# A change to a kernel

A Trainium2 kernel in raw Bass. Each change is traced through the code before it is run; then its result is given, and at the end why.

## The inputs

The reference program's inputs, by name, type and shape:

~~~text
dense_ctx: float32 [1024, 16]
ids: int32 [1024, 39]
tbl_0: float32 [12500, 16]
tbl_1: float32 [125000, 16]
tbl_2: float32 [1250, 16]
tbl_3: float32 [1250, 16]
tbl_4: float32 [125000, 16]
tbl_5: float32 [1250, 16]
tbl_6: float32 [1000, 16]
tbl_7: float32 [12500, 16]
tbl_8: float32 [12500, 16]
tbl_9: float32 [1000, 16]
tbl_10: float32 [1250, 16]
tbl_11: float32 [12500, 16]
tbl_12: float32 [1250, 16]
tbl_13: float32 [12500, 16]
tbl_14: float32 [125000, 16]
tbl_15: float32 [1250, 16]
tbl_16: float32 [12500, 16]
tbl_17: float32 [12500, 16]
tbl_18: float32 [1000, 16]
tbl_19: float32 [1000, 16]
tbl_20: float32 [1000, 16]
tbl_21: float32 [125000, 16]
tbl_22: float32 [1250, 16]
tbl_23: float32 [1000, 16]
tbl_24: float32 [12500, 16]
tbl_25: float32 [125000, 16]
tbl_26: float32 [1000, 16]
tbl_27: float32 [12500, 16]
tbl_28: float32 [125000, 16]
tbl_29: float32 [1250, 16]
tbl_30: float32 [1250, 16]
tbl_31: float32 [125000, 16]
tbl_32: float32 [1000, 16]
tbl_33: float32 [12500, 16]
tbl_34: float32 [125000, 16]
tbl_35: float32 [1250, 16]
tbl_36: float32 [1250, 16]
tbl_37: float32 [1000, 16]
tbl_38: float32 [1000, 16]
W_top1: float32 [272, 512]
b_top1: float32 [512]
W_top2: float32 [512, 256]
b_top2: float32 [256]
W_top3: float32 [256, 1]
L0_rec_w0: float32 [39, 39, 128]
L0_rec_w1: float32 [39, 64, 128]
L0_rec_w2: float32 [39, 64, 128]
L0_rec_b0: float32 [128]
L0_rec_b1: float32 [128]
L0_rec_b2: float32 [128]
~~~

## The kernel

This version passes the check below.

~~~python
from contextlib import ExitStack
import numpy as np
import concourse.bass as bass
from concourse import mybir
BATCH, FIELDS, DIM, DENSE = 1024, 39, 16, 16
SIZE = 128
HALF = SIZE // 2
HID1, HID2 = 512, 256
ST = 128
SAMPLE_TILES = BATCH // ST
COLS = 512
CT = ST * DIM // COLS
COLUMN_TILES = SAMPLE_TILES * CT
PARTS = 3
STACK = PARTS * FIELDS
DISTANCES = (FIELDS - 1) // 2
PAIR_BLOCKS = 3
PAIR_ROWS = PAIR_BLOCKS * FIELDS
PAIR_CHUNKS = -(-(DISTANCES + 1) // PAIR_BLOCKS)
PAIR_TAIL = (DISTANCES + 1 - PAIR_BLOCKS * (PAIR_CHUNKS - 1)) * FIELDS
ROWS = FIELDS * HALF
CHUNKS = -(-ROWS // 128)
TAIL = ROWS - 128 * (CHUNKS - 1)
GROUP = 4
GROUPS = CHUNKS // GROUP
SPLIT = {1: (1, 2, 3, 4), 2: (1, 2, 3)}
WHOLE = {la: tuple(g for g in range(GROUPS) if g not in SPLIT[la]) for la in (1, 2)}
GPSIMD_LOW = (2, 1)
LOW_BY_VECTOR = {la: tuple(g for g in SPLIT[la] if (la, g) != GPSIMD_LOW) for la in (1, 2)}
PAIR_GROUPS = ((0, 4), (4, PAIR_CHUNKS))
BC_ITEMS = CHUNKS // 2
RING = 4
SPLIT_RING = 2
WORK = [(la, g) for la in (1, 2) for g in range(GROUPS)]
SPLIT_WORK = [x for x in WORK if x[1] in SPLIT[x[0]]]
PER_TILE = {0: len(PAIR_GROUPS), 1: GROUPS, 2: GROUPS}
FIRST_ITEMS = -(-PAIR_CHUNKS // 2)
GATHERS = FIELDS // (CT - 1)
EARLY = 30
assert CT * len(WORK) % RING == 0 and CT * len(SPLIT_WORK) % SPLIT_RING == 0
def buffer_of(work, ring, k, what):
    return (len(work) * k + work.index(what)) % ring
def user_before(work, ring, k, what):
    tile, n = divmod(len(work) * k + work.index(what) - ring, len(work))
    return tile, work[n]
def selections():
    out = [("parts", 0, 0), ("left", 0, 0)] + [("right", 0, i) for i in range(FIRST_ITEMS)]
    out += [("rows", 0, i) for i in range(BC_ITEMS)] + [("left", 1, 0), ("parts", 0, 1)]
    for j in range(COLUMN_TILES):
        here = [("left", j + 2, 0)] + [("rows", j + 1, i) for i in range(BC_ITEMS)]
        out += [x for x in here if 0 <= x[1] < COLUMN_TILES]
        if j > 0 and j % 2 and j // CT + 1 < SAMPLE_TILES:
            out.append(("parts", j // CT + 1, j % CT // 2))
    return out
SELECTIONS = selections()
def build(nc, dense, ids, tables, w0_fwd, w0_rev, w1, w2, w_top1, w_top2, columns, select, select_right, identity, out):
    f32, f32r, bf16, i32 = mybir.dt.float32, mybir.dt.float32r, mybir.dt.bfloat16, mybir.dt.int32
    ACT, ALU = mybir.ActivationFunctionType, mybir.AluOpType
    with ExitStack() as ctx:
        def sb(name, shape, dt=f32):
            return ctx.enter_context(nc.sbuf_tensor(name, shape, dt))
        def ps(name, shape):
            return ctx.enter_context(nc.psum_tensor(name, shape, f32))
        def sem(name):
            return ctx.enter_context(nc.semaphore(name))
        select_sb = sb("select_sb", [STACK, 1 + CHUNKS, 128], bf16)
        identity_sb = sb("identity_sb", [128, 128], bf16)
        w0_sb = sb("w0_sb", [PAIR_ROWS, PAIR_CHUNKS, SIZE])
        w_whole = {la: sb(f"w{la}_whole", [128, len(WHOLE[la]) * GROUP, SIZE]) for la in (1, 2)}
        w_high = {la: sb(f"w{la}_high", [128, len(SPLIT[la]) * GROUP, SIZE], f32r) for la in (1, 2)}
        w_low = {la: sb(f"w{la}_low", [128, len(SPLIT[la]) * GROUP, SIZE], f32r) for la in (1, 2)}
        columns_sb = sb("columns_sb", [128, 3 + HID1 // 128 + 2 * (HID2 // 128)])
        bias_sb = columns_sb[:, 0:3]
        bias_top1_sb = columns_sb[:, 3:3 + HID1 // 128]
        bias_top2_sb = columns_sb[:, 3 + HID1 // 128:3 + HID1 // 128 + HID2 // 128]
        top3_sb = columns_sb[:, 3 + HID1 // 128 + HID2 // 128:]
        top1_sb = sb("top1_sb", [128, 2, HID1])
        top1_dense_sb = sb("top1_dense_sb", [DENSE, HID1])
        top2_sb = sb("top2_sb", [128, HID1 // 128, HID2])
        index_sb = sb("index_sb", [ST, FIELDS], i32)
        rows_sb = sb("rows_sb", [ST, FIELDS, DIM])
        rest_sb = sb("rest_sb", [ST, DIM, FIELDS])
        parts_sb = sb("parts_sb", [ST, DIM, PARTS, FIELDS], bf16)
        stacked = sb("stacked", [STACK, CT, COLS], bf16)
        pair_ops = sb("pair_ops", [128, 1 + PAIR_CHUNKS, COLS])
        x0_rows = sb("x0_rows", [128, CHUNKS, COLS])
        products = sb("products", [128, RING, GROUP, COLS])
        prod_high = sb("prod_high", [128, SPLIT_RING, GROUP, COLS], f32r)
        prod_low = sb("prod_low", [128, SPLIT_RING, GROUP, COLS], f32r)
        direct01 = sb("direct01", [128, 2, COLS])
        direct2 = sb("direct2", [128, 2, COLS])
        running = sb("running", [128, 2, ST])
        features = sb("features", [128, 2, ST])
        dense_sb = sb("dense_sb", [DENSE, ST])
        hidden1 = sb("hidden1", [128, HID1 // 128, ST])
        hidden2 = sb("hidden2", [128, HID2 // 128, ST])
        y_sb = sb("y_sb", [1, BATCH])
        z_ps = ps("z_ps", [128, 3, COLS])
        sel_ps = ps("sel_ps", [128, 2, 2, COLS])
        top_ps = ps("top_ps", [128, COLS])
        s_index = sem("index_loaded")
        s_const = sem("consts_loaded")
        s_w0 = sem("w0_loaded")
        s_wstage = sem("split_weights_loaded")
        s_wwhole = sem("whole_weights_loaded")
        s_top = sem("top_weights_loaded")
        s_bias = sem("biases_loaded")
        s_dense = sem("dense_loaded")
        s_stored = sem("y_stored")
        s_gathered_first = [sem("first_rows_gathered"), sem("rest_of_first_rows_gathered")]
        s_gathered = sem("rows_gathered")
        s_part_early = sem("early_parts_ready")
        s_rest_early = sem("early_rests_ready")
        s_part = sem("parts_ready")
        s_rest = sem("rests_ready")
        s_transposed = sem("parts_transposed")
        s_stacked = sem("stacked_ready")
        s_left_made = sem("left_side_selected")
        s_left = sem("left_side_ready")
        s_bc_made = sem("x0_rows_selected")
        s_bc_ready = sem("x0_rows_ready")
        s_first_made = sem("first_right_sides_selected")
        s_first = sem("first_products_ready")
        s_right = [sem(f"right_sides{g}_copied") for g in range(len(PAIR_GROUPS))]
        s_prod = {la: sem(f"products{la}_ready") for la in (0, 1, 2)}
        s_high = {la: sem(f"high{la}_ready") for la in (1, 2)}
        s_low = {la: sem(f"low{la}_ready") for la in (1, 2)}
        s_low_gpsimd = sem("low_ready_from_gpsimd")
        s_used = {la: sem(f"high{la}_used") for la in (1, 2)}
        s_mm = {la: sem(f"group{la}_contracted") for la in (0, 1, 2)}
        s_z = {la: sem(f"z{la}_taken") for la in (0, 1, 2)}
        s_wprep = sem("weights_prepared")
        s_sum = sem("sum_steps")
        s_h1 = sem("hidden1_contracted")
        s_h1r = sem("hidden1_ready")
        s_h2 = sem("hidden2_contracted")
        s_h2r = sem("hidden2_ready")
        s_y = sem("y_contracted")
        s_yr = sem("y_ready")
        def count(per_tile, u, k, more):
            return u * (CT * per_tile) + (per_tile * k + more)
        def number(u):
            return isinstance(u, int)
        def real(u, k):
            return not number(u) or 0 <= CT * u + k < COLUMN_TILES
        def selection_buffer(kind, u, k, i):
            per = 1 if kind == "parts" else CT
            at = 0 if number(u) else 1
            n = SELECTIONS.index((kind, per * at + k, i))
            if n < 2:
                return n % 2, None, 0
            before, tile, item = SELECTIONS[n - 2]
            if before == "parts":
                return n % 2, s_stacked, u * 2 + (2 * (tile - at) + item + 1)
            tile -= CT * at
            if before == "right":
                return n % 2, s_first, item + 1
            if before == "left":
                return n % 2, s_left, count(1, u, tile, 1)
            return n % 2, s_bc_ready, count(BC_ITEMS, u, tile, item + 1)
        def low_made(u, k, layer, g):
            if (layer, g) == GPSIMD_LOW:
                return s_low_gpsimd, count(1, u, k, 1)
            return s_low[layer], count(len(LOW_BY_VECTOR[layer]), u, k, LOW_BY_VECTOR[layer].index(g) + 1)
        def low_operands(k, layer, g):
            buffer = buffer_of(SPLIT_WORK, SPLIT_RING, k, (layer, g))
            return (prod_low[:, buffer, :, :], products[:, buffer_of(WORK, RING, k, (layer, g)), :, :],
                    prod_high[:, buffer, :, :].bitcast(f32), ALU.subtract)
        def wait(eng, s, value):
            if not isinstance(value, int) or value > 0:
                eng.wait_ge(s, value)
        select_right_sb = products[0:STACK, RING - 1, :, :].rearrange("p g c -> p (g c)").bitcast(bf16)[:, 0:PAIR_CHUNKS * 128].rearrange("p (c m) -> p c m", m=128)
        n_prep = 2 + 4
        n_stage = sum(len(SPLIT[la]) + 2 * (GROUPS - 1 in SPLIT[la]) for la in (1, 2))
        n_whole = sum(len(WHOLE[la]) + 2 * (GROUPS - 1 in WHOLE[la]) for la in (1, 2))
        block = ctx.enter_context(nc.Block())
        @block.sync
        def _(sp):
            ids_v = ids.rearrange("(t p) f -> t p f", p=ST)
            dense_v = dense.rearrange("c (t p) -> t c p", p=ST)
            def rights(u, k):
                if not real(u, k):
                    return
                if number(u) and CT * u + k == 1:
                    sp.wait_ge(s_left, 2)
                    sp.wait_ge(s_mm[0], PER_TILE[0])
                else:
                    sp.wait_ge(s_z[0], count(3, u, k - 1, 1))
                for g, (a, b) in enumerate(PAIR_GROUPS):
                    for c in range(a, b):
                        for n in range(PAIR_BLOCKS):
                            block = PAIR_BLOCKS * c + n
                            if block <= DISTANCES:
                                j = (block + 1) % (DISTANCES + 1)
                                sp.dma_start(pair_ops[FIELDS * n:FIELDS * (n + 1), 1 + c, :],
                                             pair_ops[j:j + FIELDS, 0, :]).then_inc(s_right[g], 16)
            def load_index(t):
                sp.dma_start(index_sb[:, :], ids_v[t, :, :]).then_inc(s_index, 16)
            load_index(0)
            sp.dma_start(identity_sb[:, :], identity).then_inc(s_const, 16)
            sp.dma_start(select_sb[:, :, :], select).then_inc(s_const, 16)
            sp.dma_start(select_right_sb, select_right).then_inc(s_const, 16)
            full = PAIR_CHUNKS - 1
            sp.dma_start(w0_sb[:, 0:full, :], w0_fwd[0:full * PAIR_ROWS, :].rearrange("(c p) s -> p c s", p=PAIR_ROWS)).then_inc(s_w0, 16)
            sp.dma_start(w0_sb[0:PAIR_TAIL, full, :], w0_fwd[full * PAIR_ROWS:, :]).then_inc(s_w0, 16)
            rev = products[:, 0, :, :].rearrange("p g c -> p (g c)").rearrange("p (c s) -> p c s", s=SIZE)
            sp.dma_start(rev[0:PAIR_ROWS, 0:full, :], w0_rev[0:full * PAIR_ROWS, :].rearrange("(c p) s -> p c s", p=PAIR_ROWS)).then_inc(s_w0, 16)
            sp.dma_start(rev[0:FIELDS, full, :], w0_rev[full * PAIR_ROWS:, :]).then_inc(s_w0, 16)
            sp.dma_start(columns_sb[:, :], columns).then_inc(s_bias, 16)
            for n, (layer, w) in enumerate(((1, w1), (2, w2))):
                stage = products[:, 1 + n, :, :].rearrange("p g c -> p (g c)").rearrange("p (c s) -> p c s", s=SIZE)
                for groups, dst, done in ((SPLIT[layer], stage, s_wstage), (WHOLE[layer], w_whole[layer], s_wwhole)):
                    for i, g in enumerate(groups):
                        have = GROUP if g < GROUPS - 1 else GROUP - 1
                        row = g * GROUP * 128
                        sp.dma_start(dst[:, i * GROUP:i * GROUP + have, :],
                                     w[row:row + 128 * have, :].rearrange("(c p) s -> p c s", p=128)).then_inc(done, 16)
                        if have < GROUP:
                            for p in (0, HALF):
                                sp.dma_start(dst[p:p + TAIL, i * GROUP + have, :], w[row + 128 * have:, :]).then_inc(done, 16)
            sp.wait_ge(s_gathered_first[0], 16 * EARLY)
            sp.wait_ge(s_gathered_first[1], 16 * (FIELDS - EARLY))
            load_index(1)
            sp.dma_start(top1_sb[0:HALF, 0, :], w_top1[HALF:SIZE, :]).then_inc(s_top, 16)
            sp.dma_start(top1_sb[HALF:SIZE, 0, :], w_top1[0:HALF, :]).then_inc(s_top, 16)
            sp.dma_start(top1_sb[:, 1, :], w_top1[SIZE:2 * SIZE, :]).then_inc(s_top, 16)
            sp.dma_start(top1_dense_sb[:, :], w_top1[2 * SIZE:, :]).then_inc(s_top, 16)
            sp.dma_start(top2_sb[:, :, :], w_top2.rearrange("(m p) n -> p m n", p=128)).then_inc(s_top, 16)
            for k in (1, 2):
                rights(0, k)
            with sp.Fori(0, SAMPLE_TILES - 1) as u:
                for k in range(1, CT + 1):
                    rights(u, k + 2)
                    if k == 1:
                        load_index(u + 2)
                        sp.dma_start(dense_sb[:, :], dense_v[u, :, :]).then_inc(s_dense, 16)
            rights(0, COLUMN_TILES - 1)
            sp.wait_ge(s_h1, SAMPLE_TILES - 1)
            sp.dma_start(dense_sb[:, :], dense_v[SAMPLE_TILES - 1, :, :]).then_inc(s_dense, 16)
            sp.wait_ge(s_yr, SAMPLE_TILES)
            sp.dma_start(out.rearrange("b one -> one b"), y_sb[:, :]).then_inc(s_stored, 16)
            sp.wait_ge(s_stored, 16)
        @block.gpsimd
        def _(pool):
            def gather(fields, done):
                for f in fields:
                    nc.gpsimd.indirect_dma_start(
                        out=rows_sb[:, f, :], out_offset=None, in_=tables[f],
                        in_offset=bass.IndirectOffsetOnAxis(ap=index_sb[:, f:f + 1], axis=0),
                    ).then_inc(done, 16)
            def rest(t, n):
                pool.wait_ge(s_part, t * PARTS + n + 1)
                src = rest_sb[:, :, :] if n else rows_sb[:, :, :].rearrange("p f d -> p d f")
                nc.gpsimd.tensor_tensor(rest_sb[:, :, :], src, parts_sb[:, :, n, :], ALU.subtract).then_inc(s_rest, 1)
            def sums(u, k):
                q = k % CT
                for n, direct in enumerate((direct01, direct2)):
                    if n == 0:
                        pool.wait_ge(s_z[0], count(3, u, k, 3))
                        pool.wait_ge(s_z[1], count(3, u, k, 3))
                    else:
                        pool.wait_ge(s_z[2], count(1, u, k, 1))
                    src = direct[:, k % 2, :]
                    half, whole, run = src[:, 0:COLS // 2], src[:, 0:ST], running[:, n, :]
                    nc.gpsimd.tensor_tensor(half, half, src[:, COLS // 2:COLS], ALU.add).then_inc(s_sum, 1)
                    pool.wait_ge(s_sum, count(6, u, k, 3 * n + 1))
                    if q == 0:
                        nc.gpsimd.tensor_tensor(run, whole, half[:, ST:2 * ST], ALU.add).then_inc(s_sum, 2)
                        continue
                    nc.gpsimd.tensor_tensor(whole, whole, half[:, ST:2 * ST], ALU.add).then_inc(s_sum, 1)
                    pool.wait_ge(s_sum, count(6, u, k, 3 * n + 2))
                    if q < CT - 1:
                        nc.gpsimd.tensor_tensor(run, run, whole, ALU.add).then_inc(s_sum, 1)
                    else:
                        nc.gpsimd.tensor_tensor(features[:, n, :], run, whole, ALU.add).then_inc(s_sum, 1)
            def pair_products(u, k):
                if not real(u, k):
                    return
                for g, (a, b) in enumerate(PAIR_GROUPS):
                    blocks = min(PAIR_BLOCKS * b, DISTANCES + 1) - PAIR_BLOCKS * a
                    pool.wait_ge(s_right[g], count(16 * blocks, u, k, 0))
                    left = pair_ops[0:PAIR_ROWS, 0:1, :].broadcast_to([PAIR_ROWS, b - a, COLS])
                    right = pair_ops[0:PAIR_ROWS, 1 + a:1 + b, :]
                    nc.gpsimd.tensor_tensor(right, left, right, ALU.mult).then_inc(s_prod[0], 1)
            def low(u, k):
                layer, g = GPSIMD_LOW
                tile, (la, gb) = user_before(SPLIT_WORK, SPLIT_RING, k, GPSIMD_LOW)
                wait(pool, s_mm[la], count(GROUPS, u, tile, gb + 1))
                pool.wait_ge(s_high[layer], count(len(SPLIT[layer]), u, k, SPLIT[layer].index(g) + 1))
                nc.gpsimd.tensor_tensor(*low_operands(k, layer, g)).then_inc(s_low_gpsimd, 1)
            pool.wait_ge(s_index, 16)
            gather(range(EARLY), s_gathered_first[0])
            gather(range(EARLY, FIELDS), s_gathered_first[1])
            pool.wait_ge(s_index, 2 * 16)
            pool.wait_ge(s_part, PARTS)
            gather(range(2 * GATHERS), s_gathered)
            pair_products(0, 1)
            gather(range(2 * GATHERS, FIELDS), s_gathered)
            low(0, 0)
            with pool.Fori(0, SAMPLE_TILES - 1) as u:
                for k in range(1, CT + 1):
                    pair_products(u, k + 1)
                    if k == 1:
                        rest(u + 1, 0)
                    sums(u, k - 1)
                    if k == 1:
                        rest(u + 1, 1)
                        pool.wait_ge(s_index, (u + 3) * 16)
                        pool.wait_ge(s_part, (u + 2) * PARTS)
                    else:
                        gather(range((k - 2) * GATHERS, (k - 1) * GATHERS), s_gathered)
                    low(u, k)
            for k in range(COLUMN_TILES - CT + 1, COLUMN_TILES):
                pair_products(0, k + 1)
                sums(0, k - 1)
                low(0, k)
            sums(0, COLUMN_TILES - 1)
            pool.wait_ge(s_gathered, 16 * FIELDS * SAMPLE_TILES)
        @block.tensor
        def _(pe):
            def transposes(u, t, h):
                buffer, taken, value = selection_buffer("parts", u, t, h)
                pe.wait_ge(s_part, (u + t) * PARTS + PARTS)
                if taken is not None:
                    pe.wait_ge(taken, value)
                dst = sel_ps[:, buffer, 0, :].bitcast(bf16)
                for d in range(DIM // 2):
                    last = nc.tensor.transpose(
                        dst[0:STACK, d * ST:(d + 1) * ST],
                        parts_sb[:, h * (DIM // 2) + d, :, :].rearrange("p s f -> p (s f)"), identity_sb[:, :])
                last.then_inc(s_transposed, 1)
            def select_left(u, k):
                if not real(u, k):
                    return
                buffer, taken, value = selection_buffer("left", u, k, 0)
                if taken is not None:
                    pe.wait_ge(taken, value)
                if k % 2 == 0:
                    pe.wait_ge(s_stacked, u * 2 + (k // 2 + 1))
                nc.tensor.matmul(sel_ps[:, buffer, 0, :], select_sb[:, 0, :], stacked[:, k % CT, :],
                                 start=True, stop=True).then_inc(s_left_made, 1)
            def select_rows(u, k, i):
                if not real(u, k):
                    return
                buffer, taken, value = selection_buffer("rows", u, k, i)
                pe.wait_ge(taken, value)
                for n in range(2):
                    last = nc.tensor.matmul(sel_ps[:, buffer, n, :], select_sb[:, 1 + 2 * i + n, :],
                                            stacked[:, k % CT, :], start=True, stop=True)
                last.then_inc(s_bc_made, 1)
            def contract(u, k, layer, g, parts=("high", "low")):
                if not real(u, k):
                    return
                z = z_ps[:, layer, :]
                if g == 0:
                    wait(pe, s_z[layer], count({0: 3, 1: 3, 2: 1}[layer], u, k, 0))
                    if layer < 2:
                        wait(pe, s_prod[layer + 1], count(GROUPS, u, k, 0))
                if layer == 0:
                    if number(u) and CT * u + k == 0:
                        pe.wait_ge(s_first, -(-PAIR_GROUPS[g][1] // 2))
                    else:
                        pe.wait_ge(s_prod[0], count(PER_TILE[0], u, k - 1, g + 1))
                    for c in range(*PAIR_GROUPS[g]):
                        rows = PAIR_ROWS if c < PAIR_CHUNKS - 1 else PAIR_TAIL
                        last = nc.tensor.matmul(z, w0_sb[0:rows, c, :], pair_ops[0:rows, 1 + c, :],
                                                start=(c == 0), stop=(c == PAIR_CHUNKS - 1))
                elif g in WHOLE[layer]:
                    buffer = buffer_of(WORK, RING, k, (layer, g))
                    pe.wait_ge(s_prod[layer], count(GROUPS, u, k, g + 1))
                    for n in range(GROUP):
                        c = GROUP * g + n
                        rows = 128 if c < CHUNKS - 1 else TAIL
                        last = nc.tensor.matmul(z, w_whole[layer][0:rows, WHOLE[layer].index(g) * GROUP + n, :],
                                                products[0:rows, buffer, n, :],
                                                start=(c == 0), stop=(c == CHUNKS - 1))
                else:
                    i = SPLIT[layer].index(g)
                    buffer = buffer_of(SPLIT_WORK, SPLIT_RING, k, (layer, g))
                    rows = [128 if GROUP * g + n < CHUNKS - 1 else TAIL for n in range(GROUP)]
                    if "high" in parts:
                        pe.wait_ge(s_high[layer], count(len(SPLIT[layer]), u, k, i + 1))
                        for n, p in enumerate(rows):
                            c = i * GROUP + n
                            high = prod_high[0:p, buffer, n, :]
                            nc.tensor.matmul(z, w_high[layer][0:p, c, :], high, start=(g == 0 and n == 0), stop=False)
                            last = nc.tensor.matmul(z, w_low[layer][0:p, c, :], high, start=False, stop=False)
                        last.then_inc(s_used[layer], 1)
                    if "low" not in parts:
                        return
                    pe.wait_ge(*low_made(u, k, layer, g))
                    for n, p in enumerate(rows):
                        last = nc.tensor.matmul(z, w_high[layer][0:p, i * GROUP + n, :], prod_low[0:p, buffer, n, :],
                                                start=False, stop=(g == GROUPS - 1 and n == GROUP - 1))
                last.then_inc(s_mm[layer], 1)
            def mlp1(t, halves=(0, 1)):
                if 0 in halves:
                    pe.wait_ge(s_sum, t * (6 * CT) + (6 * CT - 3))
                    pe.wait_ge(s_dense, t * 16 + 16)
                    for m in range(HID1 // 128):
                        cols = slice(m * 128, (m + 1) * 128)
                        nc.tensor.matmul(top_ps[:, cols], top1_sb[:, 0, cols], features[:, 0, :], start=(m == 0), stop=False)
                        nc.tensor.matmul(top_ps[:, cols], top1_dense_sb[:, cols], dense_sb[:, :], start=False, stop=False)
                if 1 in halves:
                    pe.wait_ge(s_sum, t * (6 * CT) + 6 * CT)
                    for m in range(HID1 // 128):
                        cols = slice(m * 128, (m + 1) * 128)
                        last = nc.tensor.matmul(top_ps[:, cols], top1_sb[:, 1, cols], features[:, 1, :], start=False, stop=(m == HID1 // 128 - 1))
                    last.then_inc(s_h1, 1)
            def mlp2(t):
                pe.wait_ge(s_h1r, t * (HID1 // 128) + HID1 // 128)
                for m in range(HID2 // 128):
                    cols = slice(m * 128, (m + 1) * 128)
                    for c in range(HID1 // 128):
                        last = nc.tensor.matmul(top_ps[:, cols], top2_sb[:, c, cols], hidden1[:, c, :],
                                                start=(c == 0), stop=(c == HID1 // 128 - 1))
                last.then_inc(s_h2, 1)
            def mlp3(t):
                pe.wait_ge(s_h2r, t * (HID2 // 128) + HID2 // 128)
                for c in range(HID2 // 128):
                    last = nc.tensor.matmul(top_ps[0:1, 0:ST], top3_sb[:, c:c + 1], hidden2[:, c, :],
                                            start=(c == 0), stop=(c == HID2 // 128 - 1))
                last.then_inc(s_y, 1)
            def mlp(u, k, layer):
                if k % CT == 0 and k > 0:
                    layer(u + (k // CT - 1))
            def period(u, k):
                for g in range(GROUPS):
                    contract(u, k, 1, g)
                select_left(u, k + 2)
                select_rows(u, k + 1, 0)
                contract(u, k + 1, 0, 0)
                select_rows(u, k + 1, 1)
                contract(u, k, 2, 0)
                select_rows(u, k + 1, 2)
                select_rows(u, k + 1, 3)
                mlp(u, k, mlp1)
                contract(u, k, 2, 1, ("high",))
                contract(u, k + 1, 0, 1)
                select_rows(u, k + 1, 4)
                contract(u, k, 2, 1, ("low",))
                select_rows(u, k + 1, 5)
                mlp(u, k, mlp2)
                contract(u, k, 2, 2)
                if number(u) and CT * u + k == COLUMN_TILES - 1:
                    mlp1(SAMPLE_TILES - 1, (0,))
                select_rows(u, k + 1, 6)
                select_rows(u, k + 1, 7)
                contract(u, k, 2, 3)
                select_rows(u, k + 1, 8)
                mlp(u, k, mlp3)
                contract(u, k, 2, 4)
                select_rows(u, k + 1, 9)
                if k > 0 and k % 2 and k // CT + 1 < SAMPLE_TILES:
                    transposes(u, k // CT + 1, k % CT // 2)
            def select_first(i):
                buffer, taken, value = selection_buffer("right", 0, 0, i)
                pe.wait_ge(taken, value)
                for n, c in enumerate(range(2 * i, min(2 * i + 2, PAIR_CHUNKS))):
                    last = nc.tensor.matmul(sel_ps[:, buffer, n, :], select_right_sb[:, c, :], stacked[:, 0, :], start=True, stop=True)
                last.then_inc(s_first_made, 1)
            pe.wait_ge(s_const, 3 * 16)
            transposes(0, 0, 0)
            select_left(0, 0)
            for i in range(FIRST_ITEMS):
                select_first(i)
            pe.wait_ge(s_wprep, 2)
            select_rows(0, 0, 0)
            select_rows(0, 0, 1)
            contract(0, 0, 0, 0)
            contract(0, 0, 0, 1)
            for i in range(2, BC_ITEMS):
                select_rows(0, 0, i)
            select_left(0, 1)
            transposes(0, 0, 1)
            pe.wait_ge(s_wprep, n_prep)
            pe.wait_ge(s_wwhole, n_whole * 16)
            period(0, 0)
            pe.wait_ge(s_top, 5 * 16)
            with pe.Fori(0, SAMPLE_TILES - 1) as u:
                for k in range(1, CT + 1):
                    period(u, k)
            for k in range(COLUMN_TILES - CT + 1, COLUMN_TILES):
                period(0, k)
            mlp1(SAMPLE_TILES - 1, (1,))
            mlp2(SAMPLE_TILES - 1)
            mlp3(SAMPLE_TILES - 1)
        @block.vector
        def _(dve):
            def product(u, k, layer, g):
                tile, (la, gb) = user_before(WORK, RING, k, (layer, g))
                if gb in WHOLE[la]:
                    wait(dve, s_mm[la], count(GROUPS, u, tile, gb + 1))
                else:
                    wait(dve, *low_made(u, tile, la, gb))
                if layer == 1:
                    dve.wait_ge(s_bc_ready, count(BC_ITEMS, u, k, 2 * g + 2))
                if g == 0:
                    dve.wait_ge(s_z[layer - 1], count(3, u, k, 3))
                xk = z_ps[:, layer - 1:layer, :].broadcast_to([128, GROUP, COLS])
                nc.vector.tensor_tensor(products[:, buffer_of(WORK, RING, k, (layer, g)), :, :],
                                        x0_rows[:, GROUP * g:GROUP * (g + 1), :], xk, ALU.mult).then_inc(s_prod[layer], 1)
            def low(u, k, layer, g):
                tile, (la, gb) = user_before(SPLIT_WORK, SPLIT_RING, k, (layer, g))
                wait(dve, s_mm[la], count(GROUPS, u, tile, gb + 1))
                dve.wait_ge(s_high[layer], count(len(SPLIT[layer]), u, k, SPLIT[layer].index(g) + 1))
                nc.vector.tensor_tensor(*low_operands(k, layer, g)).then_inc(s_low[layer], 1)
            def period(u, k):
                for g in (0, 1, 2):
                    product(u, k, 1, g)
                low(u, k, 1, 1)
                low(u, k, 1, 2)
                product(u, k, 1, 3)
                product(u, k, 1, 4)
                low(u, k, 1, 3)
                low(u, k, 1, 4)
                for g in range(GROUPS):
                    product(u, k, 2, g)
                low(u, k, 2, 2)
                low(u, k, 2, 3)
            def split_first(fields, gathered, value, part_done, rest_done):
                dve.wait_ge(gathered, value)
                for n in range(PARTS):
                    src = rows_sb[:, fields, :].rearrange("p f d -> p d f") if n == 0 else rest_sb[:, :, fields]
                    if n > 0:
                        dve.wait_ge(rest_done, n)
                    nc.vector.tensor_copy(parts_sb[:, :, n, fields], src).then_inc(part_done, 1)
                    if n < PARTS - 1:
                        dve.wait_ge(part_done, n + 1)
                        nc.vector.tensor_tensor(rest_sb[:, :, fields], src, parts_sb[:, :, n, fields], ALU.subtract).then_inc(rest_done, 1)
            full = PAIR_CHUNKS - 1
            rev = products[:, 0, :, :].rearrange("p g c -> p (g c)").rearrange("p (c s) -> p c s", s=SIZE)
            dve.wait_ge(s_w0, 4 * 16)
            nc.vector.tensor_tensor(w0_sb[:, 0:full, :], w0_sb[:, 0:full, :], rev[0:PAIR_ROWS, 0:full, :], ALU.add).then_inc(s_wprep, 1)
            nc.vector.tensor_tensor(w0_sb[0:FIELDS, full, :], w0_sb[0:FIELDS, full, :], rev[0:FIELDS, full, :], ALU.add).then_inc(s_wprep, 1)
            dve.wait_ge(s_wstage, n_stage * 16)
            for n, layer in enumerate((1, 2)):
                stage = products[:, 1 + n, :, :].rearrange("p g c -> p (g c)").rearrange("p (c s) -> p c s", s=SIZE)[:, 0:len(SPLIT[layer]) * GROUP, :]
                nc.vector.tensor_copy(w_high[layer][:, :, :], stage).then_inc(s_wprep, 1)
                dve.wait_ge(s_wprep, 2 + 2 * n + 1)
                nc.vector.tensor_tensor(w_low[layer][:, :, :], stage, w_high[layer][:, :, :].bitcast(f32), ALU.subtract).then_inc(s_wprep, 1)
            dve.wait_ge(s_wprep, n_prep)
            split_first(slice(0, EARLY), s_gathered_first[0], 16 * EARLY, s_part_early, s_rest_early)
            split_first(slice(EARLY, FIELDS), s_gathered_first[1], 16 * (FIELDS - EARLY), s_part, s_rest)
            for i in range(FIRST_ITEMS):
                n = min(2, PAIR_CHUNKS - 2 * i)
                buffer, _, _ = selection_buffer("right", 0, 0, i)
                dve.wait_ge(s_left, 1)
                dve.wait_ge(s_first_made, i + 1)
                nc.vector.tensor_tensor(pair_ops[0:PAIR_ROWS, 1 + 2 * i:1 + 2 * i + n, :], sel_ps[0:PAIR_ROWS, buffer, 0:n, :],
                                        pair_ops[0:PAIR_ROWS, 0:1, :].broadcast_to([PAIR_ROWS, n, COLS]), ALU.mult).then_inc(s_first, 1)
            period(0, 0)
            with dve.Fori(0, SAMPLE_TILES - 1) as u:
                for k in range(1, CT + 1):
                    period(u, k)
            for k in range(COLUMN_TILES - CT + 1, COLUMN_TILES):
                period(0, k)
        @block.scalar
        def _(act):
            def part(t, n):
                if n == 0:
                    act.wait_ge(s_gathered, t * (16 * FIELDS))
                    act.wait_ge(s_transposed, t * 2)
                    src = rows_sb[:, :, :].rearrange("p f d -> p d f")
                else:
                    act.wait_ge(s_rest, t * (PARTS - 1) + n)
                    src = rest_sb[:, :, :]
                nc.scalar.activation(parts_sb[:, :, n, :], src, ACT.Copy).then_inc(s_part, 1)
            def take_transposed(u, t, h):
                buffer, _, _ = selection_buffer("parts", u, t, h)
                act.wait_ge(s_transposed, (u + t) * 2 + h + 1)
                nc.scalar.activation(stacked[:, 2 * h:2 * h + 2, :].rearrange("p q c -> p (q c)"),
                                     sel_ps[:, buffer, 0, :].bitcast(bf16)[0:STACK, :], ACT.Copy).then_inc(s_stacked, 1)
            def take_left(u, k):
                if not real(u, k):
                    return
                buffer, _, _ = selection_buffer("left", u, k, 0)
                act.wait_ge(s_left_made, count(1, u, k, 1))
                if number(u) and CT * u + k == 1:
                    act.wait_ge(s_first, FIRST_ITEMS)
                else:
                    wait(act, s_prod[0], count(PER_TILE[0], u, k - 1, 0))
                nc.scalar.activation(pair_ops[:, 0, :], sel_ps[:, buffer, 0, :], ACT.Copy).then_inc(s_left, 1)
            def take_rows(u, k, i):
                if not real(u, k):
                    return
                buffer, _, _ = selection_buffer("rows", u, k, i)
                act.wait_ge(s_bc_made, count(BC_ITEMS, u, k, i + 1))
                if i % 2 == 0:
                    wait(act, s_prod[2], count(GROUPS, u, k - 1, i // 2 + 1))
                nc.scalar.activation(x0_rows[:, 2 * i:2 * i + 2, :], sel_ps[:, buffer, :, :], ACT.Copy).then_inc(s_bc_ready, 1)
            def high(u, k, layer, g):
                tile, (la, gb) = user_before(SPLIT_WORK, SPLIT_RING, k, (layer, g))
                wait(act, s_used[la], count(len(SPLIT[la]), u, tile, SPLIT[la].index(gb) + 1))
                if (la, gb) == GPSIMD_LOW:
                    wait(act, *low_made(u, tile, la, gb))
                act.wait_ge(s_prod[layer], count(GROUPS, u, k, g + 1))
                nc.scalar.activation(prod_high[:, buffer_of(SPLIT_WORK, SPLIT_RING, k, (layer, g)), :, :],
                                     products[:, buffer_of(WORK, RING, k, (layer, g)), :, :], ACT.Copy).then_inc(s_high[layer], 1)
            def relu(dst, src, bias, done):
                nc.scalar.activation(dst, src, ACT.Relu, bias=bias).then_inc(done, 1)
            def take_z(u, k, layer):
                if not real(u, k):
                    return
                act.wait_ge(s_mm[layer], count(PER_TILE[layer], u, k, PER_TILE[layer]))
                z, bias = z_ps[:, layer, :], bias_sb[:, layer:layer + 1]
                summed = k - 2 if number(u) or k >= 2 else k - 1
                if layer < 2:
                    dst = direct01[HALF:SIZE, k % 2, :] if layer == 0 else direct01[0:HALF, k % 2, :]
                    wait(act, s_sum, count(6, u, summed, 3))
                    relu(dst, z[HALF:SIZE, :], bias[HALF:SIZE, :], s_z[layer])
                    act.wait_ge(s_z[layer], count(3, u, k, 1))
                    relu(z[HALF:SIZE, :], z[0:HALF, :], bias[0:HALF, :], s_z[layer])
                    act.wait_ge(s_z[layer], count(3, u, k, 2))
                    relu(z[0:HALF, :], z[0:HALF, :], bias[0:HALF, :], s_z[layer])
                else:
                    if number(u) or k > 0:
                        wait(act, s_sum, count(6, u, summed, 6))
                    else:
                        act.wait_ge(s_sum, count(6, u, 0, 3))
                    relu(direct2[:, k % 2, :], z, bias, s_z[2])
            def mlp_relu1(t):
                act.wait_ge(s_h1, t + 1)
                for m in range(HID1 // 128):
                    relu(hidden1[:, m, :], top_ps[:, m * 128:(m + 1) * 128], bias_top1_sb[:, m:m + 1], s_h1r)
            def mlp_relu2(t):
                act.wait_ge(s_h2, t + 1)
                for m in range(HID2 // 128):
                    relu(hidden2[:, m, :], top_ps[:, m * 128:(m + 1) * 128], bias_top2_sb[:, m:m + 1], s_h2r)
            def mlp_out(t):
                act.wait_ge(s_y, t + 1)
                nc.scalar.activation(y_sb[:, bass.ds(t * ST, ST)], top_ps[0:1, 0:ST], ACT.Copy).then_inc(s_yr, 1)
            def mlp(u, k, step):
                if k % CT == 0 and k > 0:
                    step(u + (k // CT - 1))
            def next_part(u, k, n):
                if k > 0 and k % CT == 1 and k // CT + 1 < SAMPLE_TILES:
                    part(u + (k // CT + 1), n)
            def period(u, k):
                high(u, k, 1, 1)
                high(u, k, 1, 2)
                next_part(u, k, 0)
                if k > 0:
                    take_rows(u, k, 9)
                    if k - 1 > 0 and (k - 1) % 2 and (k - 1) // CT + 1 < SAMPLE_TILES:
                        take_transposed(u, (k - 1) // CT + 1, (k - 1) % CT // 2)
                    take_z(u, k - 1, 2)
                high(u, k, 1, 3)
                high(u, k, 1, 4)
                next_part(u, k, 1)
                take_left(u, k + 2)
                take_z(u, k, 1)
                take_rows(u, k + 1, 0)
                take_rows(u, k + 1, 1)
                high(u, k, 2, 1)
                next_part(u, k, 2)
                take_rows(u, k + 1, 2)
                take_rows(u, k + 1, 3)
                mlp(u, k, mlp_relu1)
                take_z(u, k + 1, 0)
                high(u, k, 2, 2)
                take_rows(u, k + 1, 4)
                high(u, k, 2, 3)
                mlp(u, k, mlp_relu2)
                for i in (5, 6, 7):
                    take_rows(u, k + 1, i)
                mlp(u, k, mlp_out)
                take_rows(u, k + 1, 8)
            act.wait_ge(s_bias, 16)
            take_transposed(0, 0, 0)
            take_left(0, 0)
            take_rows(0, 0, 0)
            take_rows(0, 0, 1)
            take_z(0, 0, 0)
            for i in range(2, BC_ITEMS):
                take_rows(0, 0, i)
            take_left(0, 1)
            take_transposed(0, 0, 1)
            period(0, 0)
            with act.Fori(0, SAMPLE_TILES - 1) as u:
                for k in range(1, CT + 1):
                    period(u, k)
            for k in range(COLUMN_TILES - CT + 1, COLUMN_TILES):
                period(0, k)
            take_z(0, COLUMN_TILES - 1, 2)
            mlp_relu1(SAMPLE_TILES - 1)
            mlp_relu2(SAMPLE_TILES - 1)
            mlp_out(SAMPLE_TILES - 1)
def pair_order():
    h = np.tile(np.arange(FIELDS), DISTANCES + 1)
    j = np.repeat(np.append(np.arange(1, DISTANCES + 1), 0), FIELDS)
    return h, (h + j) % FIELDS
def selection(want):
    return (np.arange(STACK)[:, None, None] % FIELDS == want[None]).astype(np.float32)
def wanted_rows():
    want = np.full((1 + CHUNKS, 128), -1)
    want[0, :PAIR_ROWS] = np.tile(np.arange(FIELDS), PAIR_BLOCKS)
    want[1:] = np.minimum(np.arange(CHUNKS * 128) // HALF, FIELDS - 1).reshape(CHUNKS, 128)
    return want
def wanted_right():
    want = np.full((PAIR_CHUNKS, 128), -1)
    right = np.append(pair_order()[1], np.full(PAIR_ROWS * PAIR_CHUNKS - (DISTANCES + 1) * FIELDS, -1))
    want[:, :PAIR_ROWS] = right.reshape(PAIR_CHUNKS, PAIR_ROWS)
    return want
def kernel(**inputs):
    import ml_dtypes
    import concourse.bacc as bacc
    from concourse.bass_utils import run_bass_kernel_spmd
    a = {name: np.ascontiguousarray(x) for name, x in inputs.items()}
    left, right = pair_order()
    w0 = a["L0_rec_w0"]
    arrays = {
        "dense": np.ascontiguousarray(a["dense_ctx"].T),
        "ids": np.concatenate([a["ids"], np.zeros((ST, FIELDS), a["ids"].dtype)]),
        "w0_fwd": w0[left, right],
        "w0_rev": w0[right, left][:DISTANCES * FIELDS],
        "w1": a["L0_rec_w1"].reshape(ROWS, SIZE),
        "w2": a["L0_rec_w2"].reshape(ROWS, SIZE),
        "w_top1": a["W_top1"], "w_top2": a["W_top2"],
        "columns": np.concatenate([a[n].reshape(-1, 128) for n in ("L0_rec_b0", "L0_rec_b1", "L0_rec_b2", "b_top1", "b_top2", "W_top3")]).T,
        "select": selection(wanted_rows()).astype(ml_dtypes.bfloat16),
        "select_right": selection(wanted_right()).astype(ml_dtypes.bfloat16),
        "identity": np.eye(128, dtype=ml_dtypes.bfloat16),
    }
    for f in range(FIELDS):
        arrays[f"tbl_{f}"] = a[f"tbl_{f}"]
    arrays = {f"in_{name}": np.ascontiguousarray(x) for name, x in arrays.items()}
    nc = bacc.Bacc("TRN2", target_bir_lowering=False, num_devices=1)
    ap = {name[3:]: nc.dram_tensor(name, x.shape, mybir.dt.from_np(x.dtype), kind="ExternalInput").ap()
          for name, x in arrays.items()}
    out = nc.dram_tensor("out_y", (BATCH, 1), mybir.dt.float32, kind="ExternalOutput").ap()
    build(nc, tables=[ap.pop(f"tbl_{f}") for f in range(FIELDS)], out=out, **ap)
    r = run_bass_kernel_spmd(nc, [arrays], core_ids=[0])
    return r.results[0]["out_y"]
~~~

## The check

Each version is built for the chip and then run in the instruction-level simulator with its race detector on. The run must end, and the outputs must be finite and agree with the reference within bounds. A version can fail by a data race, a semaphore race, a deadlock, NaN or inf, wrong values, a read of memory that it has not written, or a refusal by the build. The simulator fills memory that was never written with NaN and refuses most reads of bytes that still belong to an earlier tile. The race detector takes semaphore waits and drains, with what follows from them, as order. Queue order serves between TensorE's matmuls and transposes, except in the row-tile case below; on another engine it does not order a compute instruction's write after an earlier compute instruction's read, whatever the distance. It also counts as data races, when nothing orders them, two engines on one PSUM bank and 32-partition quadrant, reads included; two matmuls from different row tiles of one tiling mode into one bank and quadrant; and two Pool instructions in which different Q7 cores both read or both write the same 16 partitions, the cores being counted from each operand's start partition. A wait on an engine's compute instruction covers its earlier compute instructions. Most reads of SBUF or PSUM bytes last written under another tensor's name are refused, padding included.

## Change 1, to the kernel above

~~~diff
--- before.py
+++ after.py
@@ -25,8 +25,9 @@
 GROUPS = CHUNKS // GROUP
 SPLIT = {1: (1, 2, 3, 4), 2: (1, 2, 3)}
 WHOLE = {la: tuple(g for g in range(GROUPS) if g not in SPLIT[la]) for la in (1, 2)}
-GPSIMD_LOW = (2, 1)
+GPSIMD_LOW = (2, 3)
 LOW_BY_VECTOR = {la: tuple(g for g in SPLIT[la] if (la, g) != GPSIMD_LOW) for la in (1, 2)}
+ORDER = {1: (0, 1, 2, 3, 4), 2: (0, 1, 2, 4, 3)}
 PAIR_GROUPS = ((0, 4), (4, PAIR_CHUNKS))
 BC_ITEMS = CHUNKS // 2
 RING = 4
@@ -285,7 +286,7 @@
             def low(u, k):
                 layer, g = GPSIMD_LOW
                 tile, (la, gb) = user_before(SPLIT_WORK, SPLIT_RING, k, GPSIMD_LOW)
-                wait(pool, s_mm[la], count(GROUPS, u, tile, gb + 1))
+                wait(pool, s_mm[la], count(GROUPS, u, tile, ORDER[la].index(gb) + 1))
                 pool.wait_ge(s_high[layer], count(len(SPLIT[layer]), u, k, SPLIT[layer].index(g) + 1))
                 nc.gpsimd.tensor_tensor(*low_operands(k, layer, g)).then_inc(s_low_gpsimd, 1)
             pool.wait_ge(s_index, 16)
@@ -305,11 +306,12 @@
                     sums(u, k - 1)
                     if k == 1:
                         rest(u + 1, 1)
-                        pool.wait_ge(s_index, (u + 3) * 16)
-                        pool.wait_ge(s_part, (u + 2) * PARTS)
                     else:
                         gather(range((k - 2) * GATHERS, (k - 1) * GATHERS), s_gathered)
                     low(u, k)
+                    if k == 1:
+                        pool.wait_ge(s_index, (u + 3) * 16)
+                        pool.wait_ge(s_part, (u + 2) * PARTS)
             for k in range(COLUMN_TILES - CT + 1, COLUMN_TILES):
                 pair_products(0, k + 1)
                 sums(0, k - 1)
@@ -373,7 +375,7 @@
                         rows = 128 if c < CHUNKS - 1 else TAIL
                         last = nc.tensor.matmul(z, w_whole[layer][0:rows, WHOLE[layer].index(g) * GROUP + n, :],
                                                 products[0:rows, buffer, n, :],
-                                                start=(c == 0), stop=(c == CHUNKS - 1))
+                                                start=(c == 0), stop=(g == ORDER[layer][-1] and n == GROUP - 1))
                 else:
                     i = SPLIT[layer].index(g)
                     buffer = buffer_of(SPLIT_WORK, SPLIT_RING, k, (layer, g))
@@ -391,7 +393,7 @@
                     pe.wait_ge(*low_made(u, k, layer, g))
                     for n, p in enumerate(rows):
                         last = nc.tensor.matmul(z, w_high[layer][0:p, i * GROUP + n, :], prod_low[0:p, buffer, n, :],
-                                                start=False, stop=(g == GROUPS - 1 and n == GROUP - 1))
+                                                start=False, stop=(g == ORDER[layer][-1] and n == GROUP - 1))
                 last.then_inc(s_mm[layer], 1)
             def mlp1(t, halves=(0, 1)):
                 if 0 in halves:
@@ -425,34 +427,36 @@
                 if k % CT == 0 and k > 0:
                     layer(u + (k // CT - 1))
             def period(u, k):
-                for g in range(GROUPS):
+                contract(u, k, 1, 0)
+                contract(u, k, 1, 1)
+                if k - 1 > 0 and (k - 1) % 2 and (k - 1) // CT + 1 < SAMPLE_TILES:
+                    transposes(u, (k - 1) // CT + 1, (k - 1) % CT // 2)
+                for g in (2, 3, 4):
                     contract(u, k, 1, g)
                 select_left(u, k + 2)
                 select_rows(u, k + 1, 0)
                 contract(u, k + 1, 0, 0)
                 select_rows(u, k + 1, 1)
+                contract(u, k + 1, 0, 1)
                 contract(u, k, 2, 0)
                 select_rows(u, k + 1, 2)
+                contract(u, k, 2, 1)
                 select_rows(u, k + 1, 3)
                 mlp(u, k, mlp1)
-                contract(u, k, 2, 1, ("high",))
-                contract(u, k + 1, 0, 1)
+                contract(u, k, 2, 2)
                 select_rows(u, k + 1, 4)
-                contract(u, k, 2, 1, ("low",))
                 select_rows(u, k + 1, 5)
                 mlp(u, k, mlp2)
-                contract(u, k, 2, 2)
+                contract(u, k, 2, 3, ("high",))
+                select_rows(u, k + 1, 6)
                 if number(u) and CT * u + k == COLUMN_TILES - 1:
                     mlp1(SAMPLE_TILES - 1, (0,))
-                select_rows(u, k + 1, 6)
                 select_rows(u, k + 1, 7)
-                contract(u, k, 2, 3)
+                contract(u, k, 2, 4)
                 select_rows(u, k + 1, 8)
+                contract(u, k, 2, 3, ("low",))
                 mlp(u, k, mlp3)
-                contract(u, k, 2, 4)
                 select_rows(u, k + 1, 9)
-                if k > 0 and k % 2 and k // CT + 1 < SAMPLE_TILES:
-                    transposes(u, k // CT + 1, k % CT // 2)
             def select_first(i):
                 buffer, taken, value = selection_buffer("right", 0, 0, i)
                 pe.wait_ge(taken, value)
@@ -490,7 +494,7 @@
             def product(u, k, layer, g):
                 tile, (la, gb) = user_before(WORK, RING, k, (layer, g))
                 if gb in WHOLE[la]:
-                    wait(dve, s_mm[la], count(GROUPS, u, tile, gb + 1))
+                    wait(dve, s_mm[la], count(GROUPS, u, tile, ORDER[la].index(gb) + 1))
                 else:
                     wait(dve, *low_made(u, tile, la, gb))
                 if layer == 1:
@@ -502,22 +506,23 @@
                                         x0_rows[:, GROUP * g:GROUP * (g + 1), :], xk, ALU.mult).then_inc(s_prod[layer], 1)
             def low(u, k, layer, g):
                 tile, (la, gb) = user_before(SPLIT_WORK, SPLIT_RING, k, (layer, g))
-                wait(dve, s_mm[la], count(GROUPS, u, tile, gb + 1))
+                wait(dve, s_mm[la], count(GROUPS, u, tile, ORDER[la].index(gb) + 1))
                 dve.wait_ge(s_high[layer], count(len(SPLIT[layer]), u, k, SPLIT[layer].index(g) + 1))
                 nc.vector.tensor_tensor(*low_operands(k, layer, g)).then_inc(s_low[layer], 1)
             def period(u, k):
-                for g in (0, 1, 2):
+                for g in (0, 1, 2, 3):
                     product(u, k, 1, g)
                 low(u, k, 1, 1)
+                product(u, k, 1, 4)
                 low(u, k, 1, 2)
-                product(u, k, 1, 3)
-                product(u, k, 1, 4)
                 low(u, k, 1, 3)
                 low(u, k, 1, 4)
-                for g in range(GROUPS):
+                for g in (0, 1, 2):
                     product(u, k, 2, g)
+                low(u, k, 2, 1)
+                product(u, k, 2, 3)
                 low(u, k, 2, 2)
-                low(u, k, 2, 3)
+                product(u, k, 2, 4)
             def split_first(fields, gathered, value, part_done, rest_done):
                 dve.wait_ge(gathered, value)
                 for n in range(PARTS):
@@ -592,8 +597,7 @@
             def high(u, k, layer, g):
                 tile, (la, gb) = user_before(SPLIT_WORK, SPLIT_RING, k, (layer, g))
                 wait(act, s_used[la], count(len(SPLIT[la]), u, tile, SPLIT[la].index(gb) + 1))
-                if (la, gb) == GPSIMD_LOW:
-                    wait(act, *low_made(u, tile, la, gb))
+                wait(act, *low_made(u, tile, la, gb))
                 act.wait_ge(s_prod[layer], count(GROUPS, u, k, g + 1))
                 nc.scalar.activation(prod_high[:, buffer_of(SPLIT_WORK, SPLIT_RING, k, (layer, g)), :, :],
                                      products[:, buffer_of(WORK, RING, k, (layer, g)), :, :], ACT.Copy).then_inc(s_high[layer], 1)
@@ -638,14 +642,16 @@
                     part(u + (k // CT + 1), n)
             def period(u, k):
                 high(u, k, 1, 1)
+                if k > 0:
+                    take_rows(u, k, 8)
                 high(u, k, 1, 2)
                 next_part(u, k, 0)
                 if k > 0:
                     take_rows(u, k, 9)
-                    if k - 1 > 0 and (k - 1) % 2 and (k - 1) // CT + 1 < SAMPLE_TILES:
-                        take_transposed(u, (k - 1) // CT + 1, (k - 1) % CT // 2)
                     take_z(u, k - 1, 2)
                 high(u, k, 1, 3)
+                if k - 1 > 0 and (k - 1) % 2 and (k - 1) // CT + 1 < SAMPLE_TILES:
+                    take_transposed(u, (k - 1) // CT + 1, (k - 1) % CT // 2)
                 high(u, k, 1, 4)
                 next_part(u, k, 1)
                 take_left(u, k + 2)
@@ -653,19 +659,19 @@
                 take_rows(u, k + 1, 0)
                 take_rows(u, k + 1, 1)
                 high(u, k, 2, 1)
+                take_rows(u, k + 1, 2)
+                high(u, k, 2, 2)
+                take_z(u, k + 1, 0)
+                take_rows(u, k + 1, 3)
                 next_part(u, k, 2)
-                take_rows(u, k + 1, 2)
-                take_rows(u, k + 1, 3)
+                high(u, k, 2, 3)
                 mlp(u, k, mlp_relu1)
-                take_z(u, k + 1, 0)
-                high(u, k, 2, 2)
                 take_rows(u, k + 1, 4)
-                high(u, k, 2, 3)
+                take_rows(u, k + 1, 5)
                 mlp(u, k, mlp_relu2)
-                for i in (5, 6, 7):
-                    take_rows(u, k + 1, i)
+                take_rows(u, k + 1, 6)
+                take_rows(u, k + 1, 7)
                 mlp(u, k, mlp_out)
-                take_rows(u, k + 1, 8)
             act.wait_ge(s_bias, 16)
             take_transposed(0, 0, 0)
             take_left(0, 0)
~~~

### Trace

1. Hunks in order.
   - Constants: `GPSIMD_LOW` becomes (2,3), so `LOW_BY_VECTOR[2]` = (1,2). `ORDER[2]` = (0,1,2,4,3) is new.
   - Pool `low`: the `s_mm` count now goes by `ORDER`. In the Pool loop the `s_index`/`s_part` waits of k==1 move behind `low`.
   - PE `contract`: stop flags on z_ps by `ORDER`.
   - PE `period`: transposes move from the end of period k to after contract(1,1) of period k+1. Layer 0's second group moves up, and layer 2 runs 0, 1, 2, 3 high, 4, 3 low.
   - DVE: `product` and `low` count by `ORDER`; its period is reordered.
   - ACT: `high` always waits on `low_made`. Row item 8 moves into the next period, `take_transposed` to after high(1,3), `take_z(k+1,0)` earlier, and part 2 to before high(2,3).

2. Does the `s_mm[2]` numbering match what PE does? PE finishes layer 2 in the order 0, 1, 2, 4, 3. The "high" call of group 3 returns before `last.then_inc(s_mm[layer], 1)`, so only its low call increments. Group 4 gives count 5k+4 and group 3 gives 5k+5, which is `ORDER[la].index(gb) + 1`. `s_used[2]` still rises 1, 2, 3. Group 0 carries start, and the only stop in layer 2 is group 3's n=3. Group 4's test `g == ORDER[layer][-1]` is false, and its matmuls accumulate into the same open bank.

3. The products ring: 10 uses per tile, 4 slots. Predecessors are (1,0)←(2,1), (1,1)←(2,2), (1,2)←(2,3), (1,3)←(2,4) of tile k-1, then (1,4)←(1,0), (2,0)←(1,1), (2,1)←(1,2), (2,2)←(1,3), (2,3)←(1,4), (2,4)←(2,0). Whole predecessors wait on `s_mm`: (1,3) needs 5(k-1)+4, which is contract(2,4). Split ones wait on `low_made`, and a low has itself waited on its high, so both readers are finished. For (2,3) the Pool count is k at tile k-1. DVE issues its lows as 1,2,3,4 and 1,2, matching the list indices.

4. The split ring: 7 uses, 2 slots, 28 % 2 = 0. Predecessors are (1,1)←(2,2), (1,2)←(2,3) of k-1, (1,3)←(1,1), (1,4)←(1,2), (2,1)←(1,3), (2,2)←(1,4), (2,3)←(2,1). prod_high is rewritten after `s_used` (PE) and `low_made` (DVE or Pool). prod_low is rewritten after `s_mm`: low(1,1) needs 5(k-1)+3, low(1,2) needs 5k, and Pool's low(2,3) needs 5k+2. At k=0 the values are -2 and 0, and `low_made` for (2,2) is -2+2=0 and for (2,3) -1+1=0; `wait` skips these. Does the DVE write of low(2,1) precede Pool's write to that slot? contract(2,1) waits on it, and Pool waits on that contraction.

5. Does selection order still agree? SELECTIONS has left(j+2), rows(j+1,0..9), then parts for odd j. PE now issues parts at the start of period j+1, before left(j+3), so the sequence is the same. ACT takes rows 8, rows 9, transposed, left, rows 0.. in that order, and `s_bc_ready` still counts in item order. Loop k=2 gives transposes(u,1,0) and k=4 gives (u,1,1). At u=6, k=4 this is sample tile 7; in the tail k-1=29 gives 29//4+1=8, which is excluded. Rows 8 of tile 31 are taken in period 31, and those of tile 0 in the prologue.

6. Is `stacked` rewritten too early? take_transposed of h=0 at period 2 follows `s_transposed`, hence all earlier PE work, and tiles 0 and 1 were last read in periods 0 or before. h=1 at period 4 overwrites tiles 2 and 3; tile 3's rows were selected in period 2. select_left(u,4) in period 2 waits on `s_stacked` after the transposes on PE, and ACT performs the take before `take_left`.

7. A circular wait at the head of a period? ACT: high(1,1) needs products(1,1), which needs rows 3 taken and low(2,2) of k-1. Rows 8 needs PE's select after contract(2,4) of k-1, with product(2,4) behind low(2,2); both rest on earlier ACT work. high(1,2) needs Pool's low of k-1, whose high(2,3) precedes it. Rows 9 needs PE past contract(2,3 low) and mlp3; mlp_relu2 is already issued. DVE product(1,4) needs rows 9, which ACT takes before high(1,3); low(1,1) stands before product(1,4), so high(1,3) gets it. high(1,4) needs low(1,2), after product(1,4). The transposes need rows 8 taken and part 2, both earlier on ACT. No cycle here.

8. The middle. PE: left, row 0, contract(k+1,0,0), row 1, contract(k+1,0,1), contract(2,0). These need Pool's pair_products(k+1), first in Pool's period and fed by `rights`, which waits on take_z(k,0) from ACT's previous period. ACT's take_z(k+1,0) needs `s_sum` of tile k-1, n=0; at loop k==1 Pool has rest(u+1,0) before that, needing only part 0. Rows 3 needs contract(2,1), whose low(2,1) follows product(2,2) on DVE, needing nothing later of ACT. Part 2 needs rest 1, which needs sums(k-1) and part 1; take_z(k-1,2) came earlier. high(2,3) needs `s_used[2]` of group 1 and low(2,1). mlp_relu1 follows mlp1, which stands after row 3 on PE and needs sums(u,3), fed by take_z(u,3,2) early in that period.

9. The end of the period. Row 4 needs contract(2,2), with high(2,2) and low(2,2), then row 5; mlp2 waits on relu1, already issued. Rows 6 and 7 need rows 4 and 5 taken. contract(2,4) needs product(2,4), which needs `s_mm[2]` 5k+1. contract(2,3 low) needs Pool's low, which needs high(2,3). mlp_out needs mlp3, after row 8, whose buffer is freed by row 6. In period 31 mlp1(7,(0,)) waits on sums(31), n=0, which Pool reaches after low(31); that needs high(2,3) and 5·31+2, both before that PE point.

10. PSUM banks. contract(k+1,0,0) starts after `s_prod[1]` = 5(k+1) and `s_z[0]` = 3(k+1), so DVE and ACT are finished with that bank; the second group adds to it before `s_mm[0]` reaches its pair. Bank 2 starts after `s_z[2]` = k. take_z writes bank 0 after `s_mm[0]`. Each sel_ps write has its taker's wait, and the Trainium skill's PSUM page makes this per bank and quadrant; different buffers are different banks. Every top_ps use still alternates through s_h1, s_h1r, s_h2, s_h2r and s_y.

11. Pool's moved waits: gather starts at k=2, after `s_part` = 3(u+2), so rows_sb has been read by part 0 and, through s_rest and part 1, by rest 0. `load_index(u+2)` needs take_z(4u+2,0) from ACT period 4u+1, behind part 0, which waited on all gathers using the old indices. rest 0 of the next loop still follows part 2. Pair left overwrites still wait on `s_prod[0]`, and `rights(k+2)` on take_z(k+1,0), issued after take_left(k+2).

12. x0_rows: rows 8 of tile k wait on `s_prod[2]` = 5(k-1)+5, its last reader, and rows 9 follow on the same engine. Operands and sizes on Pool are those of the old low, in SBUF only, so legality does not change.

13. Weighing: no fault stands. The riskiest new access is Pool's low(2,3) into a prod_low slot beside reordered contractions; `ORDER[la].index(gb) + 1` closes it, with `low_made` for prod_high and products. The remaining risk is a wait cycle among the five queues, and the walk found none. The forecast is a pass.

Verdict before the run: it passes the check (chance of passing: 88 in 100).

### Result

The version passed the check.

## Why change 1 passed

A near version failed with a data race:

~~~text
RaceCondition: Single-core race (core 0)
WRITE(prod_high) without proper synchronization with prior op READ(prod_high) which is DVE instruction #25, but this WRITE is only synchronized with DVE instructions through #24.
Prior Instruction I-2542 : DVE TensorTensor wait:S[high1_ready]>=1 out=[dt.float32r@prod_low_set:[[4096, 128], [1, 2048]]] in=[dt.float32@products_set+2048:[[8192, 128], [1, 2048]], dt.float32@prod_high_set:[[4096, 128], [1, 2048]]] op=AluOpType.subtract  update:S[low1_ready]++1
[cut]
~~~

From that version to this one:

~~~diff
--- before.py
+++ after.py
@@ -598,6 +598,5 @@
                 tile, (la, gb) = user_before(SPLIT_WORK, SPLIT_RING, k, (layer, g))
                 wait(act, s_used[la], count(len(SPLIT[la]), u, tile, SPLIT[la].index(gb) + 1))
-                if (la, gb) == GPSIMD_LOW:
-                    wait(act, *low_made(u, tile, la, gb))
+                wait(act, *low_made(u, tile, la, gb))
                 act.wait_ge(s_prod[layer], count(GROUPS, u, k, g + 1))
                 nc.scalar.activation(prod_high[:, buffer_of(SPLIT_WORK, SPLIT_RING, k, (layer, g)), :, :],
~~~

The easiest place to break was reuse of a `prod_high` slot by ACT. `high(u, k, 1, 3)` overwrites the slot that DVE's `low(u, k, 1, 1)` reads. `s_used` covers only PE's reads.

In the passing kernel DVE ran `low(u, k, 1, 1)` and `low(u, k, 1, 2)` before `product(u, k, 1, 3)`. The wait on `s_prod[layer]` therefore covered both subtractions; only the Pool subtraction needed `if (la, gb) == GPSIMD_LOW:`.

The new DVE order is products 0 to 3, then `low(u, k, 1, 1)`. Waiting for `s_prod[1]` at 4 now reaches only `product(u, k, 1, 3)`. The near version kept the condition. Its message fits: I-2542 is a DVE subtraction that waits for `high1_ready` at 1, reads `products_set+2048` (slot 1) and slot 0 of `prod_high`. That is `low(0, 0, 1, 1)`, instruction #25, while the write is covered through #24. The writer's line is cut, so `high(0, 0, 1, 3)` is likely.

The unconditional `wait(act, *low_made(u, tile, la, gb))` closes it. It also covers `high(u, k, 1, 4)` against `low(u, k, 1, 2)`, which DVE now issues after `product(u, k, 1, 4)` (not run alone). The rule comes from the message and the check; the Trainium skill's architecture page likewise says that the engines synchronize only through semaphores.

On a chip. No chip run of this version is shown, and a pass in the simulator leaves that open.

The trace in hindsight. Step 4 decided it: "prod_high is rewritten after `s_used` (PE) and `low_made` (DVE or Pool)". That is the very wait whose absence failed in the near version, though the trace never showed that the DVE reorder had removed the older cover.

Step 10 has two false statements. "Each sel_ps write has its taker's wait": the first two entries of `SELECTIONS` get `None` and have no such wait; nothing uses their buffers earlier. "Every top_ps use still alternates through s_h1, s_h1r, s_h2, s_h2r and s_y": the next `mlp1` waits only on `s_sum` and `s_dense`, and it is `s_sum` that puts it after `mlp_out`.

The result settles the cycle search of steps 7 to 9 for the simulator.

To carry over. When work on one queue is reordered, list the buffer reuses whose only cover was a later instruction's semaphore on that queue. Check that each overwriter now waits, directly or through another engine's wait, on the reader itself or on a compute instruction that still comes after it on that queue, or that a drain and what follows from it orders the two.
